# A change to a kernel

A Trainium2 kernel in raw Bass. Each change is traced through the code before it is run; then its result is given, and at the end why.

## The inputs

From the reference program:

~~~python
kernel_name = 'mk_cond_resid_d4_seqx_r4_1e3813'
~~~

The reference program's inputs, by name, type and shape:

~~~text
x: float32 [16, 256, 256]
cond_1024: float32 [16, 256]
L0_cond_Wx: float32 [256, 256]
L0_cond_Wh: float32 [256, 256]
L0_cond_b: float32 [256]
L1_cond_Wx: float32 [256, 1024]
L1_cond_Wh: float32 [256, 1024]
L1_cond_b: float32 [1024]
L2_cond_gate_w: float32 [768, 4]
L2_cond_gate_b: float32 [4]
L2_cond_time_w: float32 [256, 8]
L2_cond_time_b: float32 [8]
L2_cond_ew1: float32 [4, 256, 1024]
L2_cond_eb1: float32 [4, 1024]
L2_cond_ew2: float32 [4, 1024, 256]
L2_cond_eb2: float32 [4, 256]
L2_cond_sw1: float32 [256, 1024]
L2_cond_sb1: float32 [1024]
L2_cond_sw2: float32 [1024, 256]
L2_cond_sb2: float32 [256]
L3_cond_base_up: float32 [256, 256]
L3_cond_base_down: float32 [256, 256]
L3_cond_ln_gamma: float32 [256]
L3_cond_ln_beta: float32 [256]
L3_cond_W1: float32 [256, 256]
L3_cond_bias1: float32 [256]
L3_cond_W2: float32 [256, 8192]
L3_cond_bias2: float32 [8192]
~~~

## The kernel

This version passes the check below. Parts that the changes do not touch are left out, as marked.

~~~python
from contextlib import ExitStack
import concourse.bass as bass
import numpy as np
from concourse import mybir
F32 = mybir.dt.float32
F16 = mybir.dt.float16
I32 = mybir.dt.int32
ALU = mybir.AluOpType
ACT = mybir.ActivationFunctionType
AX_X = mybir.AxisListType.X
P = 128
B, T, D = 16, 256, 256
C = D // P
U = 16
# ... lines 15 to 24 left out
HI, LO = 0, 1
# ... lines 26 to 35 left out
def build_program(nc, a, out, scratch):
    ctx = ExitStack()
    with ctx:
        def sb(name, shape, dt):
            return ctx.enter_context(nc.sbuf_tensor(name, shape, dt))
        def sem(name):
            return ctx.enter_context(nc.semaphore(name))
# ... lines 43 to 47 left out
        seq = sb("seq", [P, 12288], F16)
        LW = seq[:, 0:8192].rearrange("p (h w c n) -> p h w c n", h=2, w=2, c=C)
        RW = seq[:, 8192:10240].rearrange("p (h w c n) -> p h w c n", h=2, w=2, c=C)
        stage = [sb(f"stage{i}", [P, 2048], F32) for i in range(2)]
        brow = WE[0:64, 2 * SHARED].rearrange("p h n -> p (h n)")
        bias_rows = brow[:, 0:2 * 5 * D].bitcast(F32)
        bias_hi = brow[:, 10 * D:15 * D]
        before_sw2 = WE[:, 2 * SHARED + 1].rearrange("p h n -> p (h n)").bitcast(F32)
        rnn_raw = before_sw2[:, 0:2 * C * D].rearrange("p (w c n) -> p w c n", w=2, c=C)
        AW1 = before_sw2[:, 2 * C * D:3 * C * D].rearrange("p (c n) -> p c n", c=C)
        bias_pad = sb("bias_pad", [P, 5 * D], F16)
# ... lines 59 to 62 left out
        XR = seq[:, 10240:11264].rearrange("p (h c t b) -> p h c t b", h=2, c=C, t=U)
        XS = seq[:, 11264:12288].rearrange("p (g h c t b) -> p g h c t b", g=2, h=2, c=C, t=G)
# ... lines 65 to 99 left out
        cond = sb("cond", [B, D], F32)
# ... lines 101 to 103 left out
        gamma, beta = lnwb[:, 0:D], lnwb[:, D:2 * D]
# ... lines 105 to 109 left out
        rows = sb("rows", [P, 2, Q * C, R, LOW_D], F16)
        bank = [ctx.enter_context(nc.psum_tensor(f"bank{i}", [P, 512], F32)) for i in range(8)]
        FIG, OB = bank[0:2], bank[2:4]
        RB, HB, YB = bank[4], bank[5:7], bank[7]
        low_bank = HB[0][:, 256:256 + LOW_N]
        x_bank = [bank[0:4], [*bank[5:8], bank[1]]]
        mid_bank = [bank[0:2], bank[6:8]]
        place = [0]
        def late(*shape):
            n = int(np.prod(shape))
            place[0] += n
            flat = seq[:, 2 * (place[0] - n):2 * place[0]].bitcast(F32)
            names = ["i", "j", "k", "l"][:len(shape)]
            return flat.rearrange(f"p ({' '.join(names)}) -> p {' '.join(names)}", **dict(zip(names, shape)))
        lg, pr, rank, w_be = [late(E, B) for _ in range(4)]
        g1, g2 = late(B), late(B)
        before = late(E, E, B)
        oh, oh_s = late(2, E, B), late(2, E, B)
        wmask = late(E, 3, B)
        wprod = late(2, E, 3, B)
        wslot = late(2, 3, B)
        tmp_bm, b1sel = late(2, B, M), late(2, B, M)
        tmp_y = late(C, 3 * B)
        ybias = late(C, 3, B)
        idx_f = late(2, B)
        xhl_flat = XHL[:].rearrange("p h c b t -> p (h c b t)")
        xin = xhl_flat.bitcast(F32).rearrange("p (s b d) -> p s b d", s=2, b=B)
        w2_in = stage[1].rearrange("p (c n) -> p c n", c=C)
        dead = stage[0]
# ... lines 139 to 149 stand in the diff
            ld_x0 ld_x1 ld_x2 ld_x3 ld_x4 ld_x5 ld_x6 ld_x7
            ld_updown ld_low0 ld_low1 ld_low2 ld_low3 st_scratch st_out0 st_out1
            a_whi v_wlo g_const v_const pe_x a_x v_x
            pe_cond v_cond a_cond v_gate pe_gate a_gate v_xr v_x2p v_sum
            a_xr p_xr pe_rx pe_r a_rh  p_rlo p_x1 p_x1h p_x1l
            ld_gate_bias p_gate_bias a_fig_seed a_o_seed pe_fig pe_o a_fig v_ig v_c2 a_tc v_hh v_h2 v_hl v_x2
            pe_h a_g v_gh v_gl pe_d v_y
            pe_mod v_seg v_oh v_wm v_idx v_ln a_ln v_own p_b1 p_bias pe_w2 v_low a_low v_lowlo ld_bias2
            pe_ad v_ad v_x3 pe_e0 pe_e1 v_e0 v_e1 a_e0 a_e1 v_w0 v_w1 a_x3 p_x3
            pe_id pe_mid a_mid v_mid pe_out a_out""".split()
        s = {n: sem(n) for n in names}
        block = ctx.enter_context(nc.Block())
        PIECE = 256
        N_RNN, N_LSTM, N_MATRIX = 1, 16, 8
        LSTM_SPLIT = N_RNN + N_LSTM
        SHARED_SPLIT = LSTM_SPLIT + 2 * N_MATRIX
        ALL_SPLIT = SHARED_SPLIT + 2 * E * N_MATRIX
        def rnn_piece():
            flat = lambda t: t.rearrange("p w c n -> p (w c n)")
            return flat(rnn_raw), S_RNN, flat(RW[:, HI]), flat(RW[:, LO])
        def lstm_piece(i):
            w, c, gate = i // 8, i // 4 % 2, i % 4
            scale = (S_LSTM, S_LSTM / 2)[w] * (2 if gate == 3 else 1)
            at = slice(gate * D, (gate + 1) * D)
            return (stage[w][:, (i % 8) * PIECE:(i % 8 + 1) * PIECE], scale, LW[:, HI, w, c, at], LW[:, LO, w, c, at])
        def shared_piece(i):
            w, at = i // N_MATRIX, slice(i % N_MATRIX * PIECE, (i % N_MATRIX + 1) * PIECE)
            j = 2 * SHARED + w
            return stage[w][:, at], (S_W1, S_W2)[w], WE[:, j, HI, at], WE[:, j, LO, at]
        def expert_piece(j, i):
            at = slice(i * PIECE, (i + 1) * PIECE)
            part_ = lambda h: WE[:, bass.ds(j, 1), h, at].rearrange("p o n -> p (o n)")
            return stage[0][:, at], S_W1, part_(HI), part_(LO)
# ... lines 183 to 190 left out
        def small_tables(engine):
# ... lines 192 to 199 left out
            assert len(small) == N_SMALL
            for dst, src in small:
                engine.dma_start(dst, src).then_inc(s["ld_small"], 16)
        def adapter_steps(engine, step):
            first, turns = 3, 2
            for b in range(first):
                step(b, b, b > 0, True, True, True)
            for i in range(turns):
                for k in range(4):
                    step(i * 4 + (first + k), (first + k) % 4, True, True, True, True)
            for b in range(first + 4 * turns, B + 1):
                step(b, b % 4, True, b < B, b + 1 < B, b + 2 < B)
        @block.sync
        def _(sp):
            with nc.allow_non_contiguous_dma(reason="small tables, once"):
# ... lines 215 to 225 left out
                for row in (0, 32):
                    sp.dma_start(bias_rows[row:row + 1, 0:4 * D],
                                 a["L1_cond_b"].rearrange("(a n) -> a n", a=1)).then_inc(s["ld_bias"], 16)
                    sp.dma_start(bias_rows[row:row + 1, 4 * D:5 * D],
# ... lines 230 to 245 left out
                for j in range(2 * E):
                    def load_expert():
                        sp.wait_ge(s["v_wlo"], SHARED_SPLIT + j * N_MATRIX if j else LSTM_SPLIT + N_MATRIX)
                        src = a[("L2_cond_ew1", "L2_cond_ew2")[j % 2]][j // 2]
                        sp.dma_start(stage[0][:, :].rearrange("p (c n) -> p c n", c=(C, M)[j % 2]), wide(src)
# ... lines 251 to 257 left out
                    for t in range(4):
                        at = j * 1024 + t * LOW_N
                        sp.dma_start(low_bias[32 * t:32 * t + 32, :],
                                     a["L3_cond_bias2"][at:at + LOW_N].partition_broadcast(2 * B)
# ... lines 262 to 267 left out
                for dst, name in ((down, "L3_cond_base_down"), (up, "L3_cond_base_up")):
# ... lines 269 to 271 left out
                for g in range(Q * C):
                    for place, h in enumerate((HI, LO, HI) if g // C in LEFT else (HI, HI, LO)):
                        for t in range(4):
                            at = g % C * P + t * LOW_D
                            dst = scratch[place, :, g // C, at:at + LOW_D].rearrange("(b r) d -> b r d", r=R)
# ... lines 277 to 285 left out
            def step(b, r, prev, this, next1, next2):
                if not isinstance(b, int) or b + 4 < B:
# ... lines 288 to 297 left out
        def _(pool):
# ... lines 299 to 306 left out
            def rnn_step(blk, r):
# ... lines 308 to 313 left out
                nc.gpsimd.tensor_tensor(RH[:, slot, LO], rf[:, slot], RH[:, slot, HI], ALU.subtract
                                        ).then_inc(s["p_rlo"], 1)
                nc.gpsimd.tensor_tensor(x1, x, h, ALU.add).then_inc(s["p_x1"], 1)
                xs = XS[:, (r // G) % 2]
                nc.gpsimd.tensor_tensor(xs[:, HI, :, r % G, :],
                                        X[:, :, :, bass.ds(blk * U + r, 1)].rearrange("p c b o -> p c (b o)"),
                                        rf[:, slot], ALU.add).then_inc(s["p_x1h"], 1)
                pool.wait_ge(s["p_x1"], 2 * n + 1)
                pool.wait_ge(s["p_x1h"], n + 1)
                nc.gpsimd.tensor_tensor(xs[:, LO, :, r % G, :], x1s[:, slot], xs[:, HI, :, r % G, :],
                                        ALU.subtract).then_inc(s["p_x1l"], 1)
                nc.gpsimd.tensor_copy(x, x1).then_inc(s["p_x1"], 1)
            pool.wait_ge(s["a_xr"], 1)
            nc.gpsimd.tensor_tensor(XR[:, LO, 0], X[:, 0, :, 0:U].rearrange("p b t -> p t b"),
                                    XR[:, HI, 0], ALU.subtract).then_inc(s["p_xr"], 1)
# ... lines 329 to 342 left out
            for e in range(E):
# ... lines 344 to 348 left out
                if e:
                    TT(b1sel, b1sel, tmp_bm, ALU.add).then_inc(s["p_b1"], 1)
# ... lines 351 to 355 left out
            for e in range(E):
# ... lines 357 to 362 left out
                TT(flat, flat, more, ALU.add).then_inc(s["p_bias"], 1)
# ... lines 364 to 366 left out
            for b in range(B):
                for seg, (lo, hi_) in enumerate(SEGMENTS):
                    x = X[:, :, bass.ds(b, 1), lo:hi_].rearrange("p c o t -> p c (o t)")
                    y = ybias[:, :, seg, bass.ds(b, 1)].to_broadcast([P, C, hi_ - lo])
                    TT(x, x, y, ALU.add).then_inc(s["p_bias"], 1)
# ... lines 372 to 374 left out
            def x3_lo(b, slot):
                pool.wait_ge(s["a_x3"], b + 1)
                x = X[:, :, bass.ds(b, 1), :].rearrange("p c o t -> p c (o t)")
                TT(X3[:, slot, LO], x, X3[:, slot, HI], ALU.subtract).then_inc(s["p_x3"], 1)
# ... lines 379 to 382 left out
        def _(act):
            act.sem_inc(s["a_g"], M)
            with nc.allow_non_contiguous_dma(reason="small tables, once"):
                for dst, src in ((gamma[:, :], a["L3_cond_ln_gamma"].partition_broadcast(B)),
# ... lines 387 to 389 left out
                    act.dma_start(dst, src).then_inc(s["ld_first"], 16)
            act.wait_ge(s["v_ln"], 1)
            nc.scalar.activation(st[:, 1:2], st[:, 3:4], ACT.Sqrt).then_inc(s["a_ln"], 1)
            def weight_hi(piece):
                view, scale, hi, _lo = piece
                nc.scalar.activation(hi, view, ACT.Copy, scale=scale).then_inc(s["a_whi"], 1)
            def x_first_half(i):
                act.wait_ge(s["pe_x"], i + 1)
                nc.scalar.activation(x_tiles(0, i), bank[i % 4][:, :].rearrange("p (b t) -> p b t", b=4), ACT.Copy
# ... lines 399 to 402 left out
            nc.scalar.activation(XR[:, HI, 0], X[:, 0, :, 0:U].rearrange("p b t -> p t b"), ACT.Copy
# ... lines 404 to 406 left out
            for m in range(C):
# ... lines 408 to 410 left out
                hid = bank[4][:, 64 + m * B:64 + (m + 1) * B].rearrange("p (o b) -> p o b", o=1).to_broadcast([P, 2, B])
# ... lines 412 to 417 left out
            def rnn_step(blk, r):
# ... lines 419 to 421 left out
                if not isinstance(n, int) or n >= 2:
# ... lines 423 to 439 left out
            def seed(n_read, bank_, tiles, steps, done):
# ... lines 441 to 443 left out
                nc.scalar.activation(bank_[:, 0:n].rearrange("p (m t) -> p m t", t=steps * B),
                                     gate_bias[:, tiles].rearrange("p (m o) -> p m o", o=1).to_broadcast(
                                         [P, tiles.stop - tiles.start, steps * B]), ACT.Copy).then_inc(s[done], 1)
# ... lines 447 to 451 left out
            def x_hi(blk, c):
                act.wait_ge(s["pe_rx"], blk)
                nc.scalar.activation(XR[:, HI, c], X[:, c, :, blk * U:(blk + 1) * U].rearrange("p b t -> p t b"),
                                     ACT.Copy).then_inc(s["a_xr"], 1)
# ... lines 456 to 478 left out
            def block_steps(it, first, last, matrix=False):
                for u in range(U):
# ... lines 481 to 485 left out
                    if not first:
# ... lines 487 to 491 left out
                    for i in SHARED_PIECES[u] if first else ():
# ... lines 493 to 495 left out
                            act.wait_ge(s["v_const"], 6)
                        weight_hi(shared_piece(i))
                    if matrix and u == HI_WINDOW:
                        low_hi(it - 1)
                    if matrix and u in EXPERT_WINDOWS:
                        i = EXPERT_WINDOWS.index(u)
                        if i == 0:
                            act.wait_ge(s["ld_stage0"], it * 16 + 32)
                        weight_hi(expert_piece(it - 1, i))
            def low_hi(g):
                act.wait_ge(s["v_low"], g + 1)
                nc.scalar.activation(rows[:, HI, bass.ds(g, 1)].rearrange("p o r d -> p d (o r)"),
                                     low_f[:].rearrange("p (d r) -> p d r", r=R), ACT.Copy, scale=S_LOW
                                     ).then_inc(s["a_low"], 1)
            block_steps(0, True, False)
            for it in range(1, 2 * E + 1):
                block_steps(it, False, False, matrix=True)
            for it in range(2 * E + 1, NB - 1):
                block_steps(it, False, False)
            block_steps(NB - 1, False, True)
            for m in range(M):
                shared_gelu(NB * M + m, m)
                if m == 1:
                    act.wait_ge(s["v_gate"], 3)
                    nc.scalar.activation(pr, lg, ACT.Exp).then_inc(s["a_gate"], 1)
                    nc.scalar.preload_act_table_set(GELU_TANH_SET)
            act.wait_ge(s["p_b1"], 2 * E - 1)
            def x3_hi(b, slot):
                if not isinstance(b, int) or b >= 4:
# ... lines 525 to 530 stand in the diff
                    slot, m = j // M, j % M
# ... lines 532 to 537 stand in the diff
            for b in range(2):
# ... lines 539 to 549 stand in the diff
                    x3_hi(b + 2, (r + 2) % 4)
                if this:
                    for m in range(C):
                        act.wait_ge(s["pe_mid"], b * 2 + m + 1)
                        if m == 0 and (not isinstance(b, int) or b >= 2):
                            act.wait_ge(s["v_mid"], b * 2 - 2)
                        nc.scalar.activation(mid[:, slot, m, :], mid_bank[slot][m][:, 0:256], ACT.Gelu,
                                             scale=1 / S_AD).then_inc(s["a_mid"], 1)
                if next2:
                    weff_hi(0, b + 2, slot, False)
                if prev:
                    for tt in range(2):
                        act.wait_ge(s["pe_out"], b * 2 + (tt - 1))
                        if tt == 0 and (not isinstance(b, int) or b >= 3):
                            act.wait_ge(s[f"st_out{1 - slot}"], in_slot(b - 3, 1 - slot))
                        nc.scalar.activation(y4[:, 1 - slot, tt, :], bank[2 + tt][:, 0:256], ACT.Copy, scale=1 / S_AD
# ... lines 566 to 573 stand in the diff
            dve.sem_inc(s["v_gl"], M)
            dve.sem_inc(s["v_y"], 1)
            dve.sem_inc(s["v_x3"], 6)
            own = [0]
            def free(ins):
                own[0] += 1
                ins.then_inc(s["v_own"], 1)
            def link(ins):
                free(ins)
                dve.wait_ge(s["v_own"], own[0])
            V = nc.vector
            def weight_lo(n, piece):
                view, scale, hi, lo = piece
                dve.wait_ge(s["a_whi"], n + 1)
                V.scalar_tensor_tensor(lo, view, scale, hi, ALU.mult, ALU.subtract).then_inc(s["v_wlo"], 1)
            def x_out(half, i):
                dve.wait_ge(s["pe_x"], half * 8 + i + 1)
                V.tensor_copy(x_tiles(half, i), x_bank[half][i % 4][:, :].rearrange("p (b t) -> p b t", b=4)
                              ).then_inc(s["v_x"], 1)
            V.memset(bias_pad[:], 0.0).then_inc(s["v_const"], 1)
            V.memset(ones_pad[:], 1.0).then_inc(s["v_const"], 1)
            V.memset(ones_e[:, :], 1.0).then_inc(s["v_const"], 1)
            V.memset(c2[:], 0.0).then_inc(s["v_const"], 1)
            dve.wait_ge(s["ld_cond"], 16)
            link(V.reduce_sum(st[:, 0:1], cond[:, :], AX_X))
            link(V.tensor_scalar(st[:, 1:2], st[:, 0:1], 1.0 / D, None, ALU.mult))
            link(V.tensor_scalar(ln[:, :], cond[:, :], st[:, 1:2], None, ALU.subtract))
            link(V.tensor_tensor(sq[:, :], ln[:, :], ln[:, :], ALU.mult))
            link(V.reduce_sum(st[:, 2:3], sq[:, :], AX_X))
            V.tensor_scalar(st[:, 3:4], st[:, 2:3], 1.0 / D, 1e-5, ALU.mult, ALU.add).then_inc(s["v_ln"], 1)
# ... lines 604 to 606 left out
            V.tensor_copy(condT[:].rearrange("p c b -> p (c b)"), bank[4][:, 0:C * B]).then_inc(s["v_cond"], 1)
# ... lines 608 to 612 left out
            link(V.tensor_tensor(lasth(RH, LO), flat, lasth(RH, HI), ALU.subtract))
            link(V.tensor_copy(lasth(LH, HI), cond2[:]))
            V.tensor_tensor(lasth(LH, LO), cond2[:], lasth(LH, HI), ALU.subtract).then_inc(s["v_cond"], 1)
# ... lines 616 to 619 left out
            V.tensor_tensor(ln[:, :], ln[:, :], beta[:, :], ALU.add).then_inc(s["v_ln"], 1)
# ... lines 621 to 623 left out
            V.tensor_copy(lnT[:].rearrange("p c b -> p (c b)"), bank[4][:, C * B:2 * C * B]).then_inc(s["v_cond"], 1)
            dve.wait_ge(s["ld_bias"], 64)
            dve.wait_ge(s["v_const"], 4)
            def bias_parts(lo, hi_, scale):
                link(V.tensor_scalar(bias_hi[:, lo:hi_], bias_rows[:, lo:hi_], scale, None, ALU.mult))
                link(V.tensor_copy(bias_pad[0:1, lo:hi_], bias_hi[0:1, lo:hi_]))
                link(V.scalar_tensor_tensor(bias_pad[32:33, lo:hi_], bias_rows[32:33, lo:hi_], scale,
                                            bias_hi[32:33, lo:hi_], ALU.mult, ALU.subtract))
            xcb = X[:].rearrange("p c b t -> p (c b) t")
            xhl = XHL[:].rearrange("p h c b t -> p h (c b) t")
            def x_lo(blk, c):
                dve.wait_ge(s["a_xr"], 2 * blk + c)
                V.tensor_tensor(XR[:, LO, c], X[:, c, :, blk * U:(blk + 1) * U].rearrange("p b t -> p t b"),
                                XR[:, HI, c], ALU.subtract).then_inc(s["v_xr"], 1)
            def split_x2(blk, piece):
                at = bass.ds(blk * U, U)
                if piece == 0:
                    dve.wait_ge(s["v_x2"], blk * U + U)
                    V.tensor_copy(xhl[:, HI, :, at], xcb[:, :, at]).then_inc(s["v_x2p"], 1)
                elif piece == 1:
                    dve.wait_ge(s["v_x2p"], blk * 2 + 1)
                    V.tensor_tensor(xhl[:, LO, :, at], xcb[:, :, at], xhl[:, HI, :, at], ALU.subtract
                                    ).then_inc(s["v_x2p"], 1)
                else:
                    half = slice((piece - 2) * B, (piece - 1) * B)
                    V.reduce_sum(blocksum[:, half, bass.ds(blk, 1)], xcb[:, half, at], AX_X).then_inc(s["v_sum"], 1)
            def split_last(part_):
                lo, hi_, at = ((0, 12, 0), (12, U, 2))[part_]
# ... lines 652 to 654 left out
                dve.wait_ge(s["v_x2p"], (NB - 1) * 2 + at + 1)
                V.tensor_tensor(xhl[:, LO, :, t], xcb[:, :, t], xhl[:, HI, :, t], ALU.subtract
                                ).then_inc(s["v_x2p"], 1)
            def add_y(blk):
                dve.wait_ge(s["pe_d"], blk * M + 2 * M)
                at = bass.ds(blk * U, U)
                V.scalar_tensor_tensor(xcb[:, :, at], YB[:, :].rearrange("p (a t) -> p a t", t=U), 1 / S_W2,
                                       xcb[:, :, at], ALU.mult, ALU.add).then_inc(s["v_y"], 1)
            def shared_lo(tile, m):
                dve.wait_ge(s["a_g"], tile + 1)
                V.tensor_tensor(GH[:, m % 4, LO], gel[:, m % 2], GH[:, m % 4, HI], ALU.subtract
                                ).then_inc(s["v_gl"], 1)
            def split_g(tile, m):
# ... lines 668 to 671 left out
                V.tensor_tensor(GH[:, m % 4, LO], gel[:, m % 2], GH[:, m % 4, HI], ALU.subtract
                                ).then_inc(s["v_gl"], 1)
            def lstm_step(blk, u):
# ... lines 675 to 677 left out
                hl = LH[:, slot, LO].rearrange("p c b -> p (c b)")
# ... lines 679 to 683 left out
                V.scalar_tensor_tensor(fc[:], tf, 1.0, c2[:], ALU.add, ALU.mult)
                V.scalar_tensor_tensor(ig[:], ti, 1.0, tg, ALU.add, ALU.mult).then_inc(s["v_ig"], 1)
                dve.wait_ge(s["v_ig"], n + 1)
                V.scalar_tensor_tensor(c2[:], fc[:], 0.5, ig[:], ALU.mult, ALU.add).then_inc(s["v_c2"], 1)
                dve.wait_ge(s["a_tc"], n + 1)
                V.scalar_tensor_tensor(hh, to[:], 1.0, tc[:], ALU.add, ALU.mult).then_inc(s["v_hh"], 1)
                if not isinstance(n, int) or n > 0:
                    dve.wait_ge(s["v_x2"], n)
                V.scalar_tensor_tensor(h2[:], to[:], 1.0, tc[:], ALU.add, ALU.mult).then_inc(s["v_h2"], 1)
                dve.wait_ge(s["v_h2"], n + 1)
                V.tensor_tensor(hl, h2[:], hh, ALU.subtract).then_inc(s["v_hl"], 1)
                dve.wait_ge(s["p_x1"], n * 2 + 2)
                V.scalar_tensor_tensor(x, h2[:], 0.5, x, ALU.mult, ALU.add).then_inc(s["v_x2"], 1)
            dve.wait_ge(s["v_x"], 4)
            V.tensor_copy(XR[:, HI, 1], X[:, 1, :, 0:U].rearrange("p b t -> p t b")).then_inc(s["v_xr"], 1)
            bias_parts(4 * D, 5 * D, S_RNN)
            dve.sem_inc(s["v_const"], 1)
            dve.wait_ge(s["v_xr"], 1)
            V.tensor_tensor(XR[:, LO, 1], X[:, 1, :, 0:U].rearrange("p b t -> p t b"),
                            XR[:, HI, 1], ALU.subtract).then_inc(s["v_xr"], 1)
            weight_lo(0, rnn_piece())
            bias_parts(0, 3 * D, S_LSTM)
            bias_parts(3 * D, 4 * D, 2 * S_LSTM)
# ... lines 707 to 728 left out
            def seg_sums2():
                dve.wait_ge(s["v_own"], own[0])
                link(V.tensor_tensor(part[:, 0], part[:, 0], part[:, 1], ALU.add))
                link(V.tensor_tensor(segsum[:, 0:2], segsum[:, 0:2], part[:, 0, 0:2], ALU.add))
                link(V.tensor_tensor(segsum[:, 1:3], segsum[:, 1:3], part[:, 0, 2:4], ALU.add))
            def means():
                tail = segsum[:, 2:3, :].to_broadcast([P, 2, C * B])
                link(V.tensor_tensor(gate_in[:, 1:3], segsum[:, 0:2], tail, ALU.add))
                link(V.tensor_tensor(gate_in[:, 0], gate_in[:, 1], segsum[:, 1], ALU.add))
# ... lines 738 to 742 left out
            def silu_cond():
                dve.wait_ge(s["a_cond"], 3)
                link(V.scalar_tensor_tensor(silu[:], tcond[:], 1.0, cond2[:], ALU.add, ALU.mult))
                V.tensor_scalar(silu[:], silu[:], 0.25, None, ALU.mult).then_inc(s["v_seg"], 1)
            def last_weights():
                link(V.tensor_scalar(gate_last[:], gate_w[:, 0:C], 1.0 / counts[0], None, ALU.mult))
                for k in (1, 2):
                    link(V.scalar_tensor_tensor(gate_last[:], gate_w[:, C * k:C * k + C], 1.0 / counts[k], gate_last[:],
                                                ALU.mult, ALU.add))
            def modulation():
                dve.wait_ge(s["pe_mod"], 1)
                free(V.tensor_scalar(scale_e[:, :], z_e[:, B:2 * B], time_b[:, 0:1], 1.0, ALU.add, ALU.add))
                free(V.tensor_scalar(shift_e[:, :], z_e[:, 2 * B:3 * B], time_b[:, 1:2], None, ALU.add))
# ... lines 756 to 759 left out
            extras = {2: seg_sums, 3: lambda: cut_sums(HI), 4: lambda: cut_sums(LO), 5: seg_sums2, 7: means,
                      8: means2, 9: modulation, 10: last_weights, 1: silu_cond}
            def add_bias(g):
                dve.wait_ge(s["pe_w2"], g + 1)
                dve.wait_ge(s["ld_bias2"], g * 64 + 64)
                V.tensor_tensor(low_f[:], low_bank, low_bias[:], ALU.add).then_inc(s["v_low"], 1)
            def low_lo(g):
                dve.wait_ge(s["a_low"], g + 1)
                part_ = lambda h: rows[:, h, bass.ds(g, 1)].rearrange("p o r d -> p d (o r)")
                V.scalar_tensor_tensor(part_(LO), low_f[:].rearrange("p (d r) -> p d r", r=R), S_LOW, part_(HI),
                                       ALU.mult, ALU.subtract).then_inc(s["v_lowlo"], 1)
            def block_steps(it, first, last, xr, matrix=False):
                for u in range(U):
# ... lines 773 to 775 left out
                    if not first:
# ... lines 777 to 782 left out
                    for i in SHARED_PIECES[u] if first else ():
                        weight_lo(LSTM_SPLIT + i, shared_piece(i))
                    if matrix and u == ADD_WINDOW:
                        add_bias(it - 1)
                    if matrix and u == LO_WINDOW:
                        low_lo(it - 1)
                    if matrix and u in EXPERT_WINDOWS:
# ... lines 790 to 795 left out
                    if not first and u == (U - 2 if last else U - 1):
# ... lines 797 to 799 left out
            for it in range(1, 2 * E + 1):
                block_steps(it, False, False, True, matrix=True)
# ... lines 802 to 811 left out
            link(V.scalar_tensor_tensor(lg_e[:, :], z_e[:, 0:B], gate_b[:, 0:1], scale_e[:, :], ALU.add, ALU.mult))
            link(V.tensor_tensor(lg_e[:, :], lg_e[:, :], shift_e[:, :], ALU.add))
# ... lines 814 to 818 left out
            V.tensor_tensor(lg, lg_all, every(g1), ALU.subtract).then_inc(s["v_gate"], 1)
# ... lines 820 to 843 left out
            link(V.scalar_tensor_tensor(idx_f, oh[:, :, 2], 2.0, oh[:, :, 1], ALU.mult, ALU.add))
            link(V.scalar_tensor_tensor(idx_f, oh[:, :, 3], 3.0, idx_f, ALU.mult, ALU.add))
# ... lines 846 to 852 left out
            def chosen():
                link(V.tensor_tensor(w_be, oh[:, 0], oh[:, 1], ALU.add))
                link(V.tensor_tensor(w_be, w_be, pr, ALU.mult))
            def weight_sums():
                link(V.reduce_sum(g1, last_e(w_be), AX_X))
                link(V.tensor_scalar(g1, g1, 1e-8, None, ALU.add))
# ... lines 859 to 863 left out
                for e, seg in ((1, 1), (2, 0)):
                    free(V.memset(wmask[:, e, seg], 0.0))
                dve.wait_ge(s["v_own"], own[0])
                dve.sem_inc(s["v_wm"], 1)
            def slot_products():
                for k in range(2):
                    free(V.tensor_tensor(wprod[:, k], by_seg(oh_s[:, k]), wmask, ALU.mult))
                dve.wait_ge(s["v_own"], own[0])
            def slot_weights():
                for k in range(2):
                    free(V.reduce_sum(wslot[:, k], wprod[:, k].rearrange("p e s b -> p s b e"), AX_X))
                dve.wait_ge(s["v_own"], own[0])
            def up_scaled():
                dve.wait_ge(s["pe_ad"], 1)
                V.tensor_scalar(upT[:].rearrange("p c n -> p (c n)"), bank[5][:, :], S_AD, None, ALU.mult
                                ).then_inc(s["v_ad"], 1)
            def down_scaled():
                V.tensor_scalar(down, down, S_AD, None, ALU.mult).then_inc(s["v_ad"], 1)
            def routed_split(i, n):
                split_g((NB + 1) * M + i * (4 * M) + n, n)
            def routed_out(b, k, seg):
                lo, hi_ = SEGMENTS[seg]
                if seg == 0:
                    dve.wait_ge(s["pe_d"], (NB + 1) * M + b * (2 * M) + (k + 1) * M)
                    if k == 0:
                        dve.wait_ge(s["p_bias"], 2 * E + b * 3 + 3)
                    else:
                        dve.wait_ge(s["v_x3"], 6 + b * 6 + 3)
                x = X[:, :, bass.ds(b, 1), lo:hi_].rearrange("p c o t -> p (c o) t")
# ... lines 893 to 901 stand in the diff
                        up_scaled()
                    if i == 1 and n == 7:
                        down_scaled()
                    if n % M in (2, 3, 4):
                        slot = n // M - 1
                        routed_out(i * 2 + slot // 2, slot % 2, n % M - 2)
            routed_split(0, 0)
            chosen()
            routed_split(0, 1)
            weight_sums()
            routed_split(0, 2)
            weights()
            routed_split(0, 3)
            masks()
            routed_split(0, 4)
            slot_products()
            for i in range(B // 2 - 1):
                routed_pair(i, False)
# ... lines 920 to 936 stand in the diff
                    add_eff(0, b + 2, slot, False)
                if next1:
                    add_eff(1, b + 1, 1 - slot, isinstance(b, int) and b < 1)
                if this:
                    dve.wait_ge(s["a_mid"], b * 2 + 2)
                    if not isinstance(b, int) or b >= 2:
                        dve.wait_ge(s["pe_out"], b * 2 - 2)
                    V.tensor_copy(MH[:, slot, HI], mid[:, slot]).then_inc(s["v_mid"], 1)
                    dve.wait_ge(s["v_mid"], b * 2 + 1)
                    V.tensor_tensor(MH[:, slot, LO], mid[:, slot], MH[:, slot, HI], ALU.subtract
                                    ).then_inc(s["v_mid"], 1)
                if next2:
# ... lines 949 to 958 stand in the diff
            MM = nc.tensor.matmul
            def three(out_, w, x, start, stop=False):
                MM(out_, w(HI), x(HI), start=start, stop=False, skip_group_check=True)
                MM(out_, w(LO), x(HI), start=False, stop=False, skip_group_check=True)
                return MM(out_, w(HI), x(LO), start=False, stop=stop, skip_group_check=True)
            pe.sem_inc(s["pe_h"], M)
            pe.sem_inc(s["pe_d"], M)
            pe.wait_ge(s["g_const"], 5)
            pe.wait_ge(s["ld_cond"], 16)
            for c in range(C):
                last = nc.tensor.transpose(bank[4][:, c * B:(c + 1) * B], cond[:, c * P:(c + 1) * P], idf[0:B, 0:B])
            last.then_inc(s["pe_cond"], 1)
            def transpose_x(half, i):
                if i % C == 0:
                    pe.wait_ge(s[f"ld_x{half * 4 + i // C}"], 16)
                if half == 0 and i >= 4:
                    pe.wait_ge(s["v_x" if i % 2 else "a_x"], (i - 4) // 2 + 1)
                elif half == 1 and i < 4:
                    pe.wait_ge(s["v_x"], 4)
                    pe.wait_ge(s["a_x"], 4)
                elif half == 1:
                    pe.wait_ge(s["v_x"], 4 + i - 3)
                for k in range(4):
                    last = nc.tensor.transpose(x_bank[half][i % 4][:, k * P:(k + 1) * P],
                                               xin[:, half, 4 * (i // C) + k, (i % C) * P:(i % C + 1) * P], idf[:])
                last.then_inc(s["pe_x"], 1)
            for i in range(8):
                transpose_x(0, i)
            pe.wait_ge(s["v_ln"], 2)
            pe.wait_ge(s["v_cond"], 1)
            for c in range(C):
                last = nc.tensor.transpose(bank[4][:, (C + c) * B:(C + c + 1) * B], ln[:, c * P:(c + 1) * P],
# ... lines 991 to 994 left out
            for m in range(C):
                for c in range(C):
                    last = MM(bank[4][:, 64 + m * B:64 + (m + 1) * B], AW1[:, c, m * P:(m + 1) * P], lnT[:, c, :],
                              start=(m == 0 and c == 0), stop=(c == C - 1), skip_group_check=True)
            last.then_inc(s["pe_cond"], 1)
            def rnn_x(blk):
# ... lines 1001 to 1005 left out
                for m in range(C):
                    z = RB[:, m * 256:(m + 1) * 256]
                    MM(z, bias_pad[:, 4 * D + m * P:4 * D + (m + 1) * P], ones_pad[:, 0:256],
# ... lines 1009 to 1013 left out
            def rnn_step(blk, r):
# ... lines 1015 to 1017 left out
                if not isinstance(n, int) or n > 0:
                    pe.wait_ge(s["a_rh"], n)
                for m in range(C):
                    for c in range(C):
                        for h in (HI, LO):
                            MM(z[:, m, r], RW[:, h, 1, c, m * P:(m + 1) * P], RH[:, old, HI, c],
                               start=False, stop=False, skip_group_check=True)
                if not isinstance(n, int) or n > 0:
                    pe.wait_ge(s["p_rlo"], n)
                for m in range(C):
                    for c in range(C):
                        last = MM(z[:, m, r], RW[:, HI, 1, c, m * P:(m + 1) * P], RH[:, old, LO, c],
                                  start=False, stop=(c == C - 1), skip_group_check=True)
                last.then_inc(s["pe_r"], 1)
            def lstm_step(blk, u):
                n = blk * U + u
                old = (u + 1) % 2
                def tile_at(bank_, steps, i, tile):
                    at = i * steps * B + u % steps * B
                    return bank_[:, at:at + B], tile
                fig = [tile_at(FIG[u // H % 2], H, i, tile) for i, tile in enumerate(FIG_TILES)]
                o = [tile_at(OB[u // G], G, i, tile) for i, tile in enumerate(O_TILES)]
                if not isinstance(n, int) or n > 0:
                    pe.wait_ge(s["v_hh"], n)
                for gates, done in ((fig, "pe_fig"), (o, "pe_o")):
                    for z, tile in gates:
                        for c in range(C):
                            for h in (HI, LO):
                                MM(z, LW[:, h, 1, c, tile * P:(tile + 1) * P], LH[:, old, HI, c],
                                   start=False, stop=False, skip_group_check=True)
                    if gates is fig and (not isinstance(n, int) or n > 0):
                        pe.wait_ge(s["v_hl"], n)
                    for z, tile in gates:
                        for c in range(C):
                            last = MM(z, LW[:, HI, 1, c, tile * P:(tile + 1) * P], LH[:, old, LO, c],
# ... lines 1053 to 1059 left out
            def down_(tile, j, w, first, last_, ybank):
                pe.wait_ge(s["v_gl"], tile + 1)
                for c in range(C):
                    last = three(ybank[:, c * 256:(c + 1) * 256], lambda h: w(h, c),
                                 lambda h: GH[:, j % 4, h], first and c == 0, last_)
# ... lines 1065 to 1154 left out
            def block_steps(it, first, last, rx, matrix=False):
                for u in range(U):
# ... lines 1157 to 1159 left out
                    elif u == 7:
                        modulation()
                    elif u == 11:
# ... lines 1163 to 1177 left out
                    if not first:
# ... lines 1179 to 1183 left out
                    if matrix:
# ... lines 1185 to 1192 left out
            for it in range(1, 2 * E + 1):
                block_steps(it, False, False, True, matrix=True)
# ... lines 1195 to 1207 left out
            pe.wait_ge(s["ld_updown"], 32)
            pe.wait_ge(s["a_g"], (NB + 1) * M)
            for l in range(C):
                for kk in range(C):
                    last = nc.tensor.transpose(bank[5][:, l * 256 + kk * P:l * 256 + (kk + 1) * P],
                                               up[:, kk, l * P:(l + 1) * P], idf[:])
            last.then_inc(s["pe_ad"], 1)
            pe.wait_ge(s["v_idx"], 1)
            pe.wait_ge(s["v_wlo"], ALL_SPLIT)
            we = WE[:].rearrange("p j h n -> p (j h n)")
            def expert_of(b, k):
                return pe.value_load(idx[0:1, k, bass.ds(b, 1)], min_val=0, max_val=E - 1)
            def routed_hidden(b, j, expert):
                m = j % M
                tile = (NB + 1) * M + b * (2 * M) + j
                hidden(tile, lambda h, c: we[:, bass.ds(expert * (4 * C * F) + ((h * C + c) * F + m * P), P)],
                       lambda h, c: XHL[:, h, c, bass.ds(b, 1), :].rearrange("p o t -> p (o t)"),
                       bank[j % 4], lambda: pe.wait_ge(s["a_g"], tile - 3))
            def routed_down(b, j, expert):
                k, m = j // M, j % M
                if m == 0:
                    pe.wait_ge(s["v_x3"], b * 6 + 3 + 3 * k)
                down_((NB + 1) * M + b * (2 * M) + j, j,
                      lambda h, c: we[:, bass.ds(expert * (4 * M * D) + (((2 + h) * M + m) * D + c * P), P)],
                      m == 0, m == M - 1, [YB, bank[6]][k])
            def routed_pair(i, last):
                batches = [i * 2, i * 2 + 1]
                experts = {0: expert_of(i * 2, 0)}
# ... lines 1236 to 1253 stand in the diff
                    pe.wait_ge(s[f"ld_low{slot}"], in_quarter(b, slot))
                if not first:
                    pe.wait_ge(s[f"v_e{n}"], b)
                for c in range(C):
# ... lines 1258 to 1274 stand in the diff
                    matrix(0, b + 2, (r + 2) % 4, False)
                if next1:
                    matrix(1, b + 1, (r + 1) % 4, False)
                if prev:
                    if not isinstance(b, int) or b >= 2:
                        pe.wait_ge(s["a_out"], b * 2 - 2)
                    for tt in range(2):
                        for c in range(C):
                            for h in (HI, LO):
                                last = MM(bank[2 + tt][:, c * P:(c + 1) * P], X3[:, (r + 3) % 4, h, c, tt * P:(tt + 1) * P],
                                          id64[:], start=(c == h == 0), stop=False, skip_group_check=True)
                    last.then_inc(s["pe_id"], 1)
                    pe.wait_ge(s["v_mid"], b * 2)
                    pe.wait_ge(s["v_w1"], b)
# ... lines 1289 to 1299 stand in the diff
    FILL[max(2 * _m - 1, 1)].append(("h", _m))
    FILL[min(2 * _m + 2, 14)].append(("d", _m))
N_SCRATCH = 16 * Q * C * 3 * 4
N_FIRST, N_SMALL = 4, 14
LSTM_PIECES = [0, 0, 2, 2] + [1] * 12
X_STEPS = list(range(4, 12))
X_HI_FIRST, X_LO_FIRST = (11, 12), (13, 14)
X_HI, X_LO = (4, 6), (8, 10)
FIG_STEP = 10
SPLIT_WINDOWS = (0, 0, 3, 13)
SHARED_PIECES = [(u,) for u in range(U - 2)] + [(U - 2, U - 1), ()]
LOW_N = 256
LOW_D = LOW_N // R
LOW_WINDOWS = (12, 13)
ADD_WINDOW, HI_WINDOW, LO_WINDOW = 14, 14, 15
LEFT = (1, 2)
GELU_TANH_SET = "gelu_apprx_tanh_and_others"
GELU_SET = "gelu_and_others"
def kernel(**inputs):
    import numpy as _np
    import concourse.bacc as _bacc
    from concourse.bass_utils import run_bass_kernel_spmd as _run
    nc = _bacc.Bacc("TRN2", target_bir_lowering=False, num_devices=1, dynamic_dma_scratch_size=4096)
    arrays, aps = {}, {}
    for name, value in inputs.items():
        v = _np.ascontiguousarray(value)
        arrays[f"in_{name}"] = v
        aps[name] = nc.dram_tensor(f"in_{name}", v.shape, mybir.dt.from_np(v.dtype), kind="ExternalInput").ap()
    out = nc.dram_tensor("out", (B, T, D), F32, kind="ExternalOutput").ap()
    scratch = nc.dram_tensor("scratch", (3, B * R, Q, D), F16, kind="Internal").ap()
# ... lines 1330 to 1332 left out
~~~

## The check

Each version is built for the chip and then run in the instruction-level simulator with its race detector on. The run must end, and the outputs must be finite and agree with the reference within bounds. A version can fail by a data race, a semaphore race, a deadlock, NaN or inf, wrong values, a read of memory that it has not written, or a refusal by the build. The simulator fills memory that was never written with NaN and refuses most reads of bytes that still belong to an earlier tile.

## Change 1, to the kernel above

~~~diff
--- before.py
+++ after.py
@@ -139,11 +139,18 @@
         down, up, upT = [dead[:, i * C * D:(i + 1) * C * D].rearrange("p (c n) -> p c n", c=C) for i in range(3)]
         low = [stage[1][0:K3, 512 * i:512 * (i + 1)].bitcast(F16) for i in range(4)]
         adead = WE[:].rearrange("p j h n -> p (j h n)")
-        weff = adead[:, 0:4096].rearrange("p (s q h c n) -> p s q h c n", s=2, q=2, h=2, c=C)
         X3 = seq[:, 2 * place[0]:2 * place[0] + 4096].rearrange("p (s h c t) -> p s h c t", s=4, h=2, c=C)
         MH = adead[:, 6144:8192].rearrange("p (s h c t) -> p s h c t", s=2, h=2, c=C)
         fdead = adead[:, 8192:16384].bitcast(F32)
         weff_f = fdead[:, 0:2048].rearrange("p (s q c n) -> p s q c n", s=2, q=2, c=C)
+        beside = 2 * place[0] + 4096
+        assert beside + 3072 <= 12288
+        weff_home = {(0, 0): seq[:, beside:beside + 1024], (1, 0): seq[:, beside + 1024:beside + 2048],
+                     (0, 1): seq[:, beside + 2048:beside + 3072], (1, 1): adead[:, 0:1024]}
+        weff = {at: home.rearrange("p (h c n) -> p h c n", h=2, c=C) for at, home in weff_home.items()}
+        early_f = dead[:, 3 * C * D:4 * C * D].rearrange("p (c n) -> p c n", c=C)
+        EARLY = ((0, 0), (0, 1), (1, 0))
+        EARLY_PAIR = B // 2 - 2
         mid = fdead[:, 2048:3072].rearrange("p (s c t) -> p s c t", s=2, c=C)
         y4 = fdead[:, 3072:4096].rearrange("p (s k d) -> p s k d", s=2, k=2)
         names = """ld_stage0 ld_stage1 ld_small ld_first ld_cond ld_bias ld_rnn
@@ -525,6 +532,12 @@
                     act.wait_ge(s["pe_id"], b - 3)
                 nc.scalar.activation(X3[:, slot, HI], X[:, :, bass.ds(b, 1), :].rearrange("p c o t -> p c (o t)"),
                                      ACT.Copy).then_inc(s["a_x3"], 1)
+            def weff_hi(n, b, slot, first):
+                act.wait_ge(s[f"v_e{n}"], b + 1)
+                if not first:
+                    act.wait_ge(s[("pe_mid", "pe_out")[n]], b * 2 - 2)
+                src = early_f if (n, b) in EARLY else weff_f[:, slot, n]
+                nc.scalar.activation(weff[slot, n][:, HI], src, ACT.Copy).then_inc(s[f"a_e{n}"], 1)
             def routed_pair(i):
                 for n in range(4 * M):
                     j = n % (2 * M)
@@ -532,6 +545,9 @@
                     gelu((NB + 1) * M + i * (4 * M) + n, j, 1 / S_W1,
                          b1sel[:, slot, bass.ds(i * 2 + n // (2 * M), 1), m:m + 1].rearrange("p a b -> p (a b)"),
                          bank[0:4])
+                    if i == EARLY_PAIR and n in (12, 20, 28):
+                        e = EARLY[n // 8 - 1]
+                        weff_hi(*e, e[1], True)
             for i in range(B // 2 - 1):
                 routed_pair(i)
             act.wait_ge(s["v_x3"], 6 + 6 * 2)
@@ -539,11 +555,6 @@
                 x3_hi(b, b)
             routed_pair(B // 2 - 1)
             nc.scalar.preload_act_table_set(GELU_SET)
-            def weff_hi(n, b, slot, first):
-                act.wait_ge(s[f"v_e{n}"], b + 1)
-                if not first:
-                    act.wait_ge(s[("pe_mid", "pe_out")[n]], b * 2 - 2)
-                nc.scalar.activation(weff[:, slot, n, HI], weff_f[:, slot, n], ACT.Copy).then_inc(s[f"a_e{n}"], 1)
             def step(b, r, prev, this, next1, next2):
                 slot = r % 2
                 if next2:
@@ -566,8 +577,6 @@
                                              ).then_inc(s["a_out"], 1)
                 if next1:
                     weff_hi(1, b + 1, 1 - slot, isinstance(b, int) and b < 1)
-            for n, b in ((0, 0), (0, 1), (1, 0)):
-                weff_hi(n, b, b, True)
             adapter_steps(act, step)
         @block.vector
         def _(dve):
@@ -893,9 +902,32 @@
                 V.scalar_tensor_tensor(
                     x, [YB, bank[6]][k][:, :].rearrange("p (c t) -> p c t", c=C)[:, :, lo:hi_],
                     wslot[:, k, seg, bass.ds(b, 1)], x, ALU.mult, ALU.add).then_inc(s["v_x3"], 1)
+            def add_eff(n, b, slot, first):
+                dve.wait_ge(s[f"pe_e{n}"], b + 1)
+                if not first:
+                    dve.wait_ge(s[f"v_w{n}"], b - 1)
+                V.tensor_tensor(early_f if (n, b) in EARLY else weff_f[:, slot, n],
+                                bank[4 + n][:, :].rearrange("p (c n) -> p c n", c=C),
+                                (down, upT)[n], ALU.add).then_inc(s[f"v_e{n}"], 1)
+            def weff_lo(n, b, slot):
+                dve.wait_ge(s[f"a_e{n}"], b + 1)
+                src = early_f if (n, b) in EARLY else weff_f[:, slot, n]
+                V.tensor_tensor(weff[slot, n][:, LO], src, weff[slot, n][:, HI], ALU.subtract
+                                ).then_inc(s[f"v_w{n}"], 1)
+            def early_matrix(n):
+                k, stage_ = divmod(n - 8, 8)
+                if stage_ == 0:
+                    dve.wait_ge(s["v_ad"], 2)
+                    if k:
+                        dve.wait_ge(s["v_w0"], k)
+                    add_eff(*EARLY[k], EARLY[k][1], True)
+                elif stage_ == 6:
+                    weff_lo(*EARLY[k], EARLY[k][1])
             def routed_pair(i, last):
                 for n in range(5, 4 * M + (0 if last else 5)):
                     routed_split(i, n)
+                    if i == EARLY_PAIR and 8 <= n < 32:
+                        early_matrix(n)
                     if i == 0 and n == 6:
                         slot_weights()
                     if i == 1 and n == 6:
@@ -920,17 +952,6 @@
             routed_pair(B // 2 - 1, True)
             for seg in range(3):
                 routed_out(B - 1, 1, seg)
-            dve.wait_ge(s["v_ad"], 2)
-            def add_eff(n, b, slot, first):
-                dve.wait_ge(s[f"pe_e{n}"], b + 1)
-                if not first:
-                    dve.wait_ge(s[f"v_w{n}"], b - 1)
-                V.tensor_tensor(weff_f[:, slot, n], bank[4 + n][:, :].rearrange("p (c n) -> p c n", c=C),
-                                (down, upT)[n], ALU.add).then_inc(s[f"v_e{n}"], 1)
-            def weff_lo(n, b, slot):
-                dve.wait_ge(s[f"a_e{n}"], b + 1)
-                V.tensor_tensor(weff[:, slot, n, LO], weff_f[:, slot, n], weff[:, slot, n, HI], ALU.subtract
-                                ).then_inc(s[f"v_w{n}"], 1)
             def step(b, r, prev, this, next1, next2):
                 slot = r % 2
                 if next2:
@@ -949,10 +970,6 @@
                     weff_lo(0, b + 2, slot)
                 if next1:
                     weff_lo(1, b + 1, 1 - slot)
-            for n, b in ((0, 0), (0, 1), (1, 0)):
-                add_eff(n, b, b, True)
-            for n, b in ((0, 0), (0, 1), (1, 0)):
-                weff_lo(n, b, b)
             adapter_steps(dve, step)
         @block.tensor
         def _(pe):
@@ -1236,18 +1253,16 @@
                 if not last:
                     batches.append(i * 2 + 2)
                 for n in range(4 * M):
+                    if i == EARLY_PAIR and n % 8 == 4 and n < 24:
+                        if n == 20:
+                            pe.wait_ge(s["v_ad"], 1)
+                        matrix(*EARLY[n // 8], EARLY[n // 8][1], n != 12)
                     for t, job in ((n + 2, routed_hidden), (n, routed_down)):
                         p_, j = t // (2 * M), t % (2 * M)
                         if p_ < len(batches):
                             if t // M not in experts:
                                 experts[t // M] = expert_of(batches[p_], j // M)
                             job(batches[p_], j, experts[t // M])
-            first = expert_of(0, 0)
-            for j in range(2):
-                routed_hidden(0, j, first)
-            for i in range(B // 2 - 1):
-                routed_pair(i, False)
-            routed_pair(B // 2 - 1, True)
             def matrix(n, b, slot, first):
                 lq, rq = ((2, 3), (1, 0))[n]
                 if n == 0:
@@ -1258,17 +1273,25 @@
                     last = MM(bank[4 + n][:, c * 256:(c + 1) * 256], low[slot][:, lq * D + c * P:lq * D + (c + 1) * P],
                               low[slot][:, rq * D:(rq + 1) * D], start=(c == 0), stop=True, skip_group_check=True)
                 last.then_inc(s[f"pe_e{n}"], 1)
+            first = expert_of(0, 0)
+            for j in range(2):
+                routed_hidden(0, j, first)
+            for i in range(B // 2 - 1):
+                routed_pair(i, False)
+            routed_pair(B // 2 - 1, True)
             def step(b, r, prev, this, next1, next2):
                 slot = r % 2
                 if this:
                     pe.wait_ge(s["p_x3"], b + 1)
                     pe.wait_ge(s["v_w0"], b + 1)
-                    if not isinstance(b, int) or b >= 2:
+                    if b == 1:
+                        pe.wait_ge(s["v_x3"], 6 + 6 * B)
+                    if b >= 2:
                         pe.wait_ge(s["a_mid"], b * 2 - 2)
                     for m in range(C):
                         for c in range(C):
                             last = three(mid_bank[slot][m][:, 0:256],
-                                         lambda h: weff[:, slot, 0, h, c, m * P:(m + 1) * P],
+                                         lambda h: weff[slot, 0][:, h, c, m * P:(m + 1) * P],
                                          lambda h: X3[:, r, h, c, :], c == 0, c == C - 1)
                         last.then_inc(s["pe_mid"], 1)
                 if next2:
@@ -1289,11 +1312,8 @@
                     for tt in range(2):
                         for l in range(C):
                             last = three(bank[2 + tt][:, 0:256], lambda h: MH[:, 1 - slot, h, l, tt * P:(tt + 1) * P],
-                                         lambda h: weff[:, 1 - slot, 1, h, l, :], False, l == C - 1)
+                                         lambda h: weff[1 - slot, 1][:, h, l, :], False, l == C - 1)
                         last.then_inc(s["pe_out"], 1)
-            matrix(0, 0, 0, True)
-            matrix(0, 1, 1, False)
-            matrix(1, 0, 0, True)
             adapter_steps(pe, step)
 FILL = [[] for _ in range(U)]
 for _m in range(M):
~~~

### Trace

1. Hunks in order.
 - Layout: `weff` becomes a dict of four homes. Three sit in `seq` from `beside`, and (1,1) sits in `adead[:, 0:1024]`. New are `early_f` in `stage[0]`, `EARLY` and `EARLY_PAIR`.
 - ACT: `weff_hi` moves up and is called in pair 6 after tiles 12, 20 and 28 (`v_e*`, `a_e*`). The three calls before `adapter_steps` go.
 - DVE: `add_eff` and `weff_lo` move up, and `early_matrix` runs in pair 6. The tail calls and the tail `v_ad` wait go.
 - PE: `matrix` is called in pair 6 at n = 4, 12, 20 (banks 4 and 5). The tail calls go, and step 1 gains a wait on `v_x3`.

2. Space. B=16. `shared_piece` gives 8×256=2048=C·F, so F=1024 and M=8. `oh[:, :, 3]` as the last rank sum gives E=4. The `late` elements are 256 (four E·B), 32 (g1, g2), 256 (before), 256 (oh, oh_s), 192, 384, 96, 512 (tmp_bm, b1sel), 96, 96 and 32, in all 2208. So X3 spans fp16 columns 4416 to 8512, `beside` is 8512, and the homes end at 11584 ≤ 12288. The assert holds. `early_f` is `stage[0][:, 1536:2048]`, while `down, up, upT` take 0 to 1536, so they are disjoint. A home is 1024=2·2·256, which fits the rearrange.

3. Are the `seq` homes still in use? Columns 8512 to 11584 cover part of RW, XR and the start of XS, all recurrence buffers. ACT writes a home only after `v_e0`, which DVE raises after `pe_e0`, which PE raises from a matmul of pair 6, behind every recurrence matmul. The Trainium skill's TensorE page states that MATMULs complete in program order. The producers of RW/XR/XS fed those matmuls. The regions are dead by then.

4. Is `early_f` still staging expert weights? PE passes `pe.wait_ge(s["v_wlo"], ALL_SPLIT)` before routing, and each `v_wlo` follows its `a_whi`. Both readers of `stage[0]` are finished before `pe_e0`. The `down`/`up` loads do not reach column 1536. Closed.

5. Home (1,1) is expert 0's weights, which the routed matmuls read. Its first writer is `weff_hi(1, b + 1, 1 - slot, ...)` at step 0, waiting `v_e1` ≥ 2. That needs `pe_e1` = 2, from `matrix(1, 1, ...)` in PE step 0, issued after `routed_pair(B // 2 - 1, True)`. All routed reads precede it. `weff_f`, `mid`, `MH` and `y4` also lie in WE. Their first writes wait on `pe_e0` ≥ 3, `pe_e1` ≥ 2, `pe_mid` or `a_mid`, all behind PE step 0. The early three avoid `weff_f` through `early_f`. That is what the move demands.

6. Indices. PE: n=4 gives EARLY[0]=(0,0), first; n=12 gives (0,1), not first, waiting `v_e0` ≥ 1; n=20 gives (1,0), first, after `v_ad` ≥ 1. DVE: n=8, 16, 24 do `add_eff` for k=0, 1, 2, and n=14, 22, 30 do `weff_lo`. ACT: 12//8-1=0, 20//8-1=1, 28//8-1=2. The orders match, and pair 6 lies in `range(7)` with DVE's n running 5 to 36. `matrix` is defined before the first call of `routed_pair`.

7. Could these waits cycle? PE issues (0,0) at n=4, having issued hidden tiles up to 5. DVE at n=8 needs gelu 8 and `pe_e0` ≥ 1; PE reaches hidden 8 at n=6. ACT at n=12 needs DVE's n=8. PE at n=12 needs the same. DVE n=14 needs `a_e0` ≥ 1, and ACT raised it after tile 12. DVE n=16 needs `pe_e0` ≥ 2 from PE n=12. ACT n=20 needs DVE n=16. DVE n=22 needs ACT n=20. PE n=20 needs an old `v_ad`. DVE n=24 needs PE n=20, ACT n=28 needs DVE n=24, DVE n=30 needs ACT n=28. Each wait points backwards in tile number. No cycle.

8. The single `early_f`. DVE writes it at n=8, ACT reads it, DVE reads it in `weff_lo` after `a_e0`, and the next write follows `dve.wait_ge(s["v_w0"], k)`. `v_w0` = 1 implies both readers are done; k=2 likewise. DVE's read of its own write is ordered through `v_e` then `a_e`. Closed.

9. PSUM. Bank 5 held the `up` transposes; `up_scaled` reads it and raises `v_ad` to 1, and PE waits for that at n=20. `down_scaled` makes 2, which `add_eff` waits for. Bank 4 was RB and the gate scratch; no printed routed access uses it (hidden 0 to 3, down 7 and 6), and the routing index PE waits on follows the gate. Refills: `matrix(0,1)` waits `v_e0` ≥ 1, `matrix(0,2)` in step 0 waits ≥ 2, and `matrix(1,1)` waits `v_e1` ≥ 1, so each prior read is finished.

10. Ordering lost with the tail. Formerly `v_w0` ≥ 1 came after the last `routed_out`; now it comes in pair 6.
 - Step 0 writes banks 0 and 1. The last `routed_down` waited `v_gl` of the last tile, which follows its gelu, so the ACT reads of banks 0 to 3 are over.
 - Step 1 writes banks 6 and 7, which `routed_out` reads. The new `pe.wait_ge(s["v_x3"], 6 + 6 * B)` is 102. The seed is 6 and 16·2·3=96 increments follow, so 102 means every read is done. Step 1's write is closed.

11. X reads in `x3_hi(b + 2)` carry no `v_x3` wait for b ≥ 2, and `v_e0` no longer implies that X is final. Is X[2] at ACT step 0 ordered? PE's `routed_down` for b=14, k=0 waited `v_x3` ≥ 14·6+3=87, past batch 12's total of 84. Later hidden tiles raise `pe_h`, which ACT's gelu awaits, so batches 2 and 3 are covered. X[14] is read at ACT step 12, long after a `pe_mid` from PE step 1 behind `v_x3` ≥ 102. Pool's low half follows `a_x3`. Ordered.

12. Later trips. At b=5, `weff_hi(0,7,1,False)` waits `pe_mid` ≥ 12, the end of step 5's reads of that slot; `weff_hi(1,6,0,False)` waits `pe_out` ≥ 10, the end of batch 4's use. Last, b=16 has only `prev`, reading weff[1,1] for batch 15 after `v_w1` ≥ 16. All b are Python ints, so `(n, b) in EARLY` and `b >= 2` are legal.

13. Low tables: `matrix(0, ...)` waits `ld_low{slot}` itself, and (1,0) follows (0,0) on slot 0. The SP waits before the first low load are left out. A printed reason for that load to need the end of routing is absent, though an unseen one could matter.

14. Weighing: the riskiest new access is step 1's write of banks 6 and 7 after `v_w0` lost its meaning, closed by `pe.wait_ge(s["v_x3"], 6 + 6 * B)`. No fault was found in the printed lines, so a pass is forecast, with the unseen low load and the bank 4 history as the remaining doubt.

Verdict before the run: it passes the check (chance of passing: 85 in 100).

### Result

The version passed the check. It also gave the right result on a Trainium2 chip.

## Why change 1 passed

A near version failed with a data race:

~~~text
PsumBankConflict: PSUM bank conflict (core 0): DVE READ(bank6) and the earlier PE WRITE(bank6) both use PSUM bank 6, partitions 0-31, and nothing orders them: the earlier instruction is PE instruction #23076 and engine DVE is only synchronized with PE instructions through #23055.
Prior Instruction I-51222 :  PE Matmult out=[dt.float32@bank6_set:[[512, 128], [1, 256]]] in=[dt.float16@seq_set+5696:[[12288, 128], [1, 256]], dt.float16@seq_set+10304:[[12288, 128], [1, 128]]] start_tensor_calc=False stop_tensor_calc=False tile_size=(128, 128) tile_position=(0, 0) 
[cut]
~~~

From that version to this one:

~~~diff
--- before.py
+++ after.py
@@ -1285,5 +1285,7 @@
                     pe.wait_ge(s["p_x3"], b + 1)
                     pe.wait_ge(s["v_w0"], b + 1)
-                    if not isinstance(b, int) or b >= 2:
+                    if b == 1:
+                        pe.wait_ge(s["v_x3"], 6 + 6 * B)
+                    if b >= 2:
                         pe.wait_ge(s["a_mid"], b * 2 - 2)
                     for m in range(C):
~~~

The change makes `v_w0` rise inside pair 6, at the `weff_lo` calls of n=14 and n=22, instead of after the last `routed_out`. PE's `pe.wait_ge(s["v_w0"], b + 1)` therefore no longer shows that DVE has finished reading banks 6 and 7, which `mid_bank[1]` reuses at step 1. The line that restores the order is `pe.wait_ge(s["v_x3"], 6 + 6 * B)`: the seed of 6 plus 16·6 = 96 increments gives 102, reached only when every `routed_out` has completed.

The near version lacks exactly that wait and has no other wait in its place for b = 1. Its message names a DVE read of bank 6 and a PE matmul writing bank 6. The PE operands identify the step: `seq_set+5696` is X3 slot 1, HI, c = 1 (4416 + 1024 + 256), and `seq_set+10304` is `weff[1, 0]` LO, c = 1 (9536 + 512 + 256). That is a step with r = 1 writing `mid_bank[1][0]`. It is step 1, because steps 5, 9 and 13 come behind `pe.wait_ge(s["v_mid"], b * 2)`, and DVE raises `v_mid` only after its last `routed_out`. The printed DVE reader of bank 6 during routing is `routed_out`, k = 1; its instruction is cut from the message.

The deciding rule comes from the message and the Trainium skill's PSUM page: two engines on one bank and quadrant need an ordering. The kernel before the change got it from the tail placement of `add_eff` and `weff_lo`.

The trace in hindsight. The forecast was right. Step 10 decided it: it saw that `v_w0` had lost its meaning and closed banks 6 and 7 with the value 102; the near version's failure confirms that this wait carries the load. Step 5 has one incomplete detail: "Their first writes wait on `pe_e0` ≥ 3, `pe_e1` ≥ 2, `pe_mid` or `a_mid`" leaves out `y4`, whose writer waits on `pe_out`; its conclusion stands, since the first `pe_out` comes after PE step 0. The other numbers recount correctly, among them 2208, 8512, 11584, 87 and 84. Step 13 rested on left-out low loads, and step 9 partly on unprinted bank 4 history; the pass settles both for the simulator, and the chip run gave the right result.

To carry over. When work is moved earlier and its semaphore is also what a later engine uses to reuse PSUM banks, list every earlier access that the old position ordered, and check that the reuse of each bank is still ordered after its last reader.
